# A change to a kernel

A Trainium2 kernel in Tile for eight cores. Each change is traced through the code before it is run; then its result is given, and at the end why.

## The inputs

From the reference program:

~~~python
kernel_name = 'mk_adj_resnorm_d2_adj_r2_9432c3'
~~~

The reference program's inputs, by name, type and shape, before any split over the cores:

~~~text
x: bfloat16 [5120, 64]
adj: bfloat16 [5120, 5120]
L0_gnn_W_u: bfloat16 [64, 64]
L0_gnn_diag_u: bfloat16 [2048]
L0_gnn_par_u: bfloat16 [2]
L0_gnn_W_i: bfloat16 [64, 64]
L0_gnn_diag_i: bfloat16 [3072]
L0_gnn_par_i: bfloat16 [2]
L0_gnn_ln_gamma: bfloat16 [64]
L0_gnn_ln_beta: bfloat16 [64]
L1_gnn_W: bfloat16 [64, 64]
L1_gnn_b: bfloat16 [64]
~~~

## The kernel

This version passes the check below.

~~~python
from concourse import bass, mybir
BF = mybir.dt.bfloat16
F32 = mybir.dt.float32
ALU = mybir.AluOpType
ACTF = mybir.ActivationFunctionType
ENG = mybir.EngineType
AX = mybir.AxisListType
SHARD = ("core_a", "core_b", "hbm")
GROUPS = [list(range(8))]
EPS = 1e-5
PIECES = ((0, 1), (2, 3), (4,))
G1 = 384
def input_shard_spec():
    return {"x": (SHARD, None), "adj": (None, SHARD)}
def cols(ap, a):
    return ap[:, a:512:4] if a < 4 else ap[:, 512:640]
def kernel(tc, ins, outs):
    nc = tc.nc
    V, S, T, P, Y = nc.vector, nc.scalar, nc.tensor, nc.gpsimd, nc.sync
    out = outs[0]
    adj = ins["adj"]
    with (
        tc.sbuf_pool(name="big", bufs=1) as big,
        tc.sbuf_pool(name="work", bufs=1) as wk,
        tc.psum_pool(name="ps", bufs=1) as ps,
    ):
        A = big.tile([128, 40, 640], BF, name="A")
        AT = big.tile([128, 5, 40, 128], BF, name="AT")
        eall = big.tile([128, 8, 5 * 65], BF, name="eall")
        recv = [big.tile([128, 8, len(pc) * 64], BF, name=f"recv{i}") for i, pc in enumerate(PIECES)]
        zall = [big.tile([128, 8, len(pc) * 64], BF, name=f"zall{i}") for i, pc in enumerate(PIECES)]
        gath = big.tile([128, 8, 320], BF, name="gath")
        def bank(n, shape, dt, name):
            return ps.tile(shape, dt, name=name, tag=f"b{n}")
        xb = wk.tile([128, 5, 64], BF, name="xb")
        d40 = wk.tile([40, 128], BF, name="d40")
        wui = wk.tile([128, 2, 64], BF, name="wui")
        par = wk.tile([128, 4], BF, name="par")
        gd = wk.tile([128, 2, 128], BF, name="gd")
        bb = wk.tile([128, 64], BF, name="bb")
        w1 = wk.tile([128, 128], BF, name="w1")
        def load(g, lo, hi):
            r0 = 640 * g
            Y.dma_start(
                out=A[:, 5 * g : 5 * g + 4, lo:hi],
                in_=adj[r0 : r0 + 512, lo:hi].rearrange("(p a) c -> p a c", a=4),
            )
            Y.dma_start(out=A[:, 5 * g + 4, lo:hi], in_=adj[r0 + 512 : r0 + 640, lo:hi])
        manual = tc.manual_schedule(engines={ENG.PE, ENG.DVE, ENG.Activation, ENG.SP, ENG.Pool})
        manual.__enter__()
        Y.dma_start(out=xb[:, 0:4, :], in_=ins["x"][0:512, :].rearrange("(p a) f -> p a f", a=4))
        S.dma_start(out=d40[0:16, :], in_=ins["L0_gnn_diag_u"][:].rearrange("(r p) -> r p", p=128))
        Y.dma_start(out=xb[:, 4, :], in_=ins["x"][512:640, :])
        S.dma_start(out=d40[16:40, :], in_=ins["L0_gnn_diag_i"][:].rearrange("(r p) -> r p", p=128))
        for g in range(3):
            load(g, 0, G1)
        S.preload_act_table(ACTF.Sqrt)
        P.memset(w1[:], 0.0)
        idx = wk.tile([128, 136], BF, name="idx")
        P.memset(idx[:], 1.0)
        P.affine_select(idx[:], idx[:], pattern=[[1, 136]], base=-8, channel_multiplier=-1,
                        compare_op=ALU.is_equal, fill=0.0)
        ident = idx[:, 8:136]
        for r in range(2):
            P.dma_start(out=wui[64 * r : 64 * r + 64, 0, :], in_=ins["L0_gnn_W_u"][:, :])
            P.dma_start(out=wui[64 * r : 64 * r + 64, 1, :], in_=ins["L0_gnn_W_i"][:, :])
        P.dma_start(out=par[:, 0:2], in_=ins["L0_gnn_par_u"][:].partition_broadcast(128))
        P.dma_start(out=par[:, 2:4], in_=ins["L0_gnn_par_i"][:].partition_broadcast(128))
        idd = wk.tile([40, 2, 40], BF, name="idd")
        P.memset(idd[:], 0.0)
        P.tensor_copy(idd[0:16, 0, :], ident[0:16, 0:40])
        P.tensor_tensor(idd[:, 1, :], ident[0:40, 0:40], idd[:, 0, :], ALU.subtract)
        for r in range(2):
            P.dma_start(out=w1[64 * r : 64 * r + 64, 64 * r : 64 * r + 64], in_=ins["L1_gnn_W"][:, :])
        for i, n in enumerate(("L0_gnn_ln_gamma", "L0_gnn_ln_beta")):
            P.dma_start(out=gd[:, i, 0:64], in_=ins[n][:].partition_broadcast(128))
        P.dma_start(out=bb[:], in_=ins["L1_gnn_b"][:].partition_broadcast(128))
        epsc = wk.tile([128, 1], F32, name="epsc")
        P.memset(epsc[:], EPS)
        cb = wk.tile([128, 128], BF, name="cb")
        om = wk.tile([128, 2], BF, name="om")
        P.memset(cb[:], 0.0)
        P.memset(cb[0:64, 0:64], -1.0 / 64)
        P.memset(cb[64:128, 64:128], -1.0 / 64)
        P.tensor_tensor(cb[:], cb[:], ident, ALU.add)
        P.memset(om[:], 0.0)
        P.memset(om[0:64, 0:1], 1.0)
        P.memset(om[64:128, 1:2], 1.0)
        vpid = nc.vector.partition_id()
        np_ = len(PIECES)
        with tc.collective(
            replica_groups=GROUPS,
            shared_outs=[eall[:], *[r[:] for r in recv], *[z[:] for z in zall], gath[:]],
            sems=3 + 2 * np_,
        ) as cc:
            sem_e, sem_g, sem_h, sem_z = cc.sems[0], cc.sems[1:3], cc.sems[3 : 3 + np_], cc.sems[3 + np_ : 3 + 2 * np_]
            xm = wk.tile([128, 5], F32, name="xm")
            V.tensor_reduce(xm[:], xb[:], AX.X, ALU.add)
            V.tensor_scalar(xm[:], xm[:], 1.0 / 64, None, ALU.mult)
            xc = wk.tile([128, 5, 64], F32, name="xc")
            V.tensor_tensor(xc[:], xb[:], xm[:].unsqueeze(2).to_broadcast([128, 5, 64]), ALU.subtract)
            eown = wk.tile([128, 5, 65], BF, name="eown")
            V.memset(eown[:, :, 64:65], 1.0)
            pxx = bank(2, [128, 3, 128], BF, "pxx")
            for q in range(3):
                n = 128 if q < 2 else 64
                T.transpose(pxx[0:n, q, :], xb[:].rearrange("p a f -> p (a f)")[:, 128 * q : 128 * q + n], ident)
            xt = wk.tile([128, 3, 128], BF, name="xt")
            V.tensor_copy(xt[:, 0:2, :], pxx[:, 0:2, :])
            V.tensor_copy(xt[0:64, 2, :], pxx[0:64, 2, :])
            wsum = wk.tile([128, 2], F32, name="wsum")
            V.tensor_reduce(wsum[:], wui[:], AX.X, ALU.add)
            V.tensor_scalar(wsum[:], wsum[:], 1.0 / 64, None, ALU.mult)
            wc = wk.tile([128, 2, 64], BF, name="wc")
            V.tensor_tensor(wc[:], wui[:], wsum[:].unsqueeze(2).to_broadcast([128, 2, 64]), ALU.subtract)
            pd = bank(0, [128, 5, 2, 8], F32, "pd")
            for a in range(4):
                for r in range(4):
                    T.matmul(pd[32 * r : 32 * r + 32, a, :, :], lhsT=d40[:, a::4], rhs=idd[:, :, r:40:5],
                             start=True, stop=True, tile_position=(0, 32 * r), skip_group_check=True)
            T.matmul(pd[:, 4, :, :], lhsT=d40[:], rhs=idd[:, :, 4:40:5], start=True, stop=True, skip_group_check=True)
            py0 = bank(1, [128, 3, 128], F32, "py0")
            py1 = bank(3, [128, 2, 128], F32, "py1")
            yw = [(py0, py1)[a % 2][:, a // 2, :] for a in range(5)]
            for a in range(5):
                r = 64 * (a % 2)
                T.matmul(yw[a], lhsT=xt[r : r + 64, a // 2, :], rhs=wc[r : r + 64, :, :].rearrange("p i f -> p (i f)"),
                         start=True, stop=True, skip_group_check=True)
            pp = wk.tile([128, 2], F32, name="pp")
            V.tensor_tensor(pp[:], par[:, 0:4:2], par[:, 1:4:2], ALU.mult)
            dloc = wk.tile([128, 2, 5], F32, name="dloc")
            for i in range(2):
                V.tensor_scalar(dloc[:, i, :].unsqueeze(2), pd[:, :, i, bass.ds(vpid, 1)], pp[:, i : i + 1], None, ALU.mult)
            for a in range(5):
                V.scalar_tensor_tensor(xc[:, a, :], yw[a][:, 0:64], dloc[:, 0, a : a + 1], xc[:, a, :], ALU.mult, ALU.add)
            for a in range(5):
                V.scalar_tensor_tensor(eown[:, a, 0:64], yw[a][:, 64:128], dloc[:, 1, a : a + 1], xc[:, a, :], ALU.mult, ALU.add)
            inc = cc.remote_dma_broadcast_einops(
                eall[:], eown[:].rearrange("p a f -> p (a f)"), remote_sem=sem_e, repeat="R p f -> S p R f"
            )
            cc.wait_inc(sem_e, inc, acquire=[eall[:]])
            gate = wk.tile([1, 64], BF, name="gate")
            Y.dma_start(out=gate[:], in_=eown[0:1, 4, 0:64])
            for g in range(3, 8):
                load(g, 0, G1)
            for g in range(8):
                load(g, G1, 640)
            pt = bank(7, [128, 400], F32, "pt")
            evac = [0]
            def copy_out(dst, src):
                evac[0] += 1
                if evac[0] % 2:
                    V.tensor_copy(dst, src)
                else:
                    S.copy(dst, src)
            rot = [0]
            def transposes(cs, js, banks):
                tp = bank(banks[rot[0] % len(banks)], [128, len(cs), len(js), 128], BF, "tp")
                rot[0] += 1
                for ji, j in enumerate(js):
                    for ci, c in enumerate(cs):
                        T.transpose(tp[:, ci, ji, :], A[:, j, 128 * c : 128 * c + 128], ident)
                copy_out(AT[:, cs[0] : cs[-1] + 1, js[0] : js[-1] + 1, :], tp[:])
            first = [True]
            def pass1(cs, k):
                for a in range(5):
                    for c in cs:
                        T.matmul(
                            pt[:, 65 * c : 65 * c + 65], lhsT=A[:, 5 * k + a, 128 * c : 128 * c + 128],
                            rhs=eall[:, k, 65 * a : 65 * a + 65],
                            start=first[0], stop=(k == 7 and a == 4), skip_group_check=True,
                        )
                        first[0] = False
            C1, C2 = [0, 1, 2], [3, 4]
            LAG = 3
            allb = [4, 5, 6, 2, 0, 1, 3]
            def params():
                P.tensor_copy(gd[:, :, 64:128], gd[:, :, 0:64])
                pg = bank(0, [128, 2, 128], BF, "pg")
                for i in range(2):
                    T.transpose(pg[:, i, :], gd[:, i, :], ident)
                gcol = wk.tile([128, 1], F32, name="gcol")
                V.tensor_copy(gcol[:], pg[:, 0, 0:1])
                bth = wk.tile([128, 128], BF, name="bth")
                V.tensor_scalar(bth[:], pg[:, 1, :], 0.5, None, ALU.mult)
                cb2 = wk.tile([128, 128], BF, name="cb2")
                P.tensor_scalar(cb2[:], cb[:], 2.0, None, ALU.mult)
                pcw = bank(1, [128, 128], F32, "pcw")
                T.matmul(pcw[:], lhsT=cb[:], rhs=w1[:], start=True, stop=True)
                cw2 = wk.tile([128, 128], BF, name="cw2")
                V.tensor_scalar(cw2[:], pcw[:], 2.0, None, ALU.mult)
                r1 = wk.tile([128, 2, 65], BF, name="r1")
                V.tensor_scalar(r1[:, :, 0:64], pcw[:].rearrange("p (a f) -> p a f", a=2), gcol[:, 0:1], None, ALU.mult)
                P.tensor_scalar(r1[:, :, 64:65], om[:].unsqueeze(2), gcol[:, 0:1], None, ALU.mult)
                r2 = wk.tile([128, 2, 2], BF, name="r2")
                P.tensor_copy(r2[:, :, 0:1], om[:].unsqueeze(2))
                P.tensor_scalar(r2[:, :, 1:2], om[:].unsqueeze(2), gcol[:, 0:1], gcol[:, 0:1], ALU.mult, ALU.mult)
                pX = bank(2, [128, 320], F32, "pX")
                pxc = bank(0, [128, 320], F32, "pxc")
                pgx = bank(3, [128, 3, 128], F32, "pgx")
                for q in range(3):
                    n = 128 if q < 2 else 64
                    for dst, rhs in ((pX, cw2), (pxc, cb2)):
                        T.matmul(dst[:, 128 * q : 128 * q + n], lhsT=xt[0:n, q, :], rhs=rhs[0:n, 0:n], start=True, stop=False)
                        T.matmul(dst[:, 128 * q : 128 * q + n], lhsT=bth[0:n, :], rhs=rhs[0:n, 0:n], start=False, stop=True)
                    T.matmul(pgx[0:n, q, :], lhsT=cb2[0:n, 0:n], rhs=xt[0:n, q, :], start=True, stop=False)
                    T.matmul(pgx[0:n, q, :], lhsT=cb2[0:n, 0:n], rhs=bth[0:n, :], start=False, stop=True)
                X = wk.tile([128, 5, 64], F32, name="X")
                S.copy(X[:].rearrange("p a f -> p (a f)"), pX[:])
                x2c = wk.tile([128, 5, 64], F32, name="x2c")
                S.copy(x2c[:].rearrange("p a f -> p (a f)"), pxc[:])
                sqx = wk.tile([128, 5, 64], F32, name="sqx")
                P.tensor_tensor(sqx[:], x2c[:], x2c[:], ALU.mult)
                gxt = wk.tile([128, 3, 128], F32, name="gxt")
                V.tensor_scalar(gxt[:, 0:2, :], pgx[:, 0:2, :], gcol[:, 0:1], None, ALU.mult)
                V.tensor_scalar(gxt[0:64, 2, :], pgx[0:64, 2, :], gcol[0:64, 0:1], None, ALU.mult)
                s5 = wk.tile([128, 5], F32, name="s5")
                V.tensor_reduce(s5[:], sqx[:], AX.X, ALU.add)
                sel = wk.tile([128, 896], BF, name="sel")
                P.memset(sel[:], 1.0)
                P.affine_select(sel[:], sel[:], pattern=[[1, 896]], base=-384, channel_multiplier=-1,
                                compare_op=ALU.is_equal, fill=0.0)
                return r1, r2, X, x2c, gxt, s5, sel
            for k in range(8):
                transposes(C1, [5 * k, 5 * k + 1], allb)
                transposes(C1, [5 * k + 2, 5 * k + 3], allb)
                transposes(C1, [5 * k + 4], allb)
                if k == 2:
                    r1, r2, X, x2c, gxt, s5, sel = params()
                if k >= LAG:
                    pass1(C1, k - LAG)
            for k in range(8 - LAG, 8):
                pass1(C1, k)
            t = wk.tile([128, 5, 64], BF, name="t")
            ptv = pt[:, 0:325].rearrange("p (c f) -> p c f", f=65)
            V.tensor_copy(t[:, 0:3, :], ptv[:, 0:3, 0:64])
            ph = [bank(a, [128, 8, 64], F32, f"ph{a}") for a in range(5)]
            opened = set()
            def pass2(a, k, cs, last):
                for c in cs:
                    T.matmul(ph[a][:, k, :], lhsT=AT[:, c, 5 * k + a, :], rhs=t[:, c, :],
                             start=(a not in opened), stop=(last and c == cs[-1]), skip_group_check=True)
                    opened.add(a)
            rot[0] = 0
            for k in range(8):
                transposes(C2, [5 * k, 5 * k + 1, 5 * k + 2], [5, 6])
                transposes(C2, [5 * k + 3, 5 * k + 4], [5, 6])
                if k >= 1:
                    pass1(C2, k - 1)
                for a in range(5):
                    pass2(a, k, C1, False)
            pass1(C2, 7)
            V.tensor_copy(t[:, 3:5, :], ptv[:, 3:5, 0:64])
            deg = wk.tile([128, 5], F32, name="deg")
            V.tensor_scalar(deg[:].unsqueeze(2), ptv[:, :, 64:65], 1.0, None, ALU.add)
            dsp = wk.tile([128, 5, 2], BF, name="dsp")
            for i, pc in enumerate(PIECES):
                nb = len(pc)
                hs = wk.tile([128, 8, nb, 64], BF, name=f"hs{i}")
                for ai, a in enumerate(pc):
                    for k in range(8):
                        pass2(a, k, C2, True)
                    if a % 2 == 0:
                        S.copy(hs[:, :, ai, :], ph[a][:])
                    else:
                        V.tensor_copy(hs[:, :, ai, :], ph[a][:])
                inc = cc.remote_dma_broadcast_einops(
                    recv[i][:], hs[:].rearrange("p k a f -> p k (a f)"), remote_sem=sem_h[i], rearrange="R p S f -> S p R f"
                )
                cc.wait_inc(sem_h[i], inc, acquire=[recv[i][:]])
            V.tensor_copy(dsp[:, :, 0], deg[:])
            V.tensor_tensor(dsp[:, :, 1], deg[:], dsp[:, :, 0], ALU.subtract)
            pdg = bank(5, [128, 4, 2], F32, "pdg")
            for a in range(4):
                for c in range(4):
                    o = 384 - 128 * c + a
                    T.matmul(pdg[:, a, :], lhsT=sel[:, o : o + 509 : 4], rhs=dsp[:, c, :],
                             start=(c == 0), stop=(c == 3), skip_group_check=True)
            degl = wk.tile([128, 5], F32, name="degl")
            V.tensor_reduce(degl[:, 0:4], pdg[:], AX.X, ALU.add)
            V.tensor_copy(degl[:, 4:5], deg[:, 4:5])
            pos = wk.tile([128, 5], F32, name="pos")
            V.tensor_scalar(pos[:], degl[:], 0.0, None, ALU.is_gt)
            dinv = wk.tile([128, 5], F32, name="dinv")
            V.tensor_scalar(dinv[:], degl[:], 1e-30, None, ALU.max)
            S.activation(dinv[:], dinv[:], ACTF.Sqrt)
            V.reciprocal(dinv[:], dinv[:])
            V.tensor_tensor(dinv[:], dinv[:], pos[:], ALU.mult)
            L = [dict() for _ in PIECES]
            def ln_a(i):
                d, pc = L[i], PIECES[i]
                n, q = 64 * len(pc), pc[0] // 2
                pht = bank((6, 5, 6)[i], [128, 128], F32, "pht")
                for s in range(8):
                    T.matmul(pht[0:n, :], lhsT=recv[i][:, s, :], rhs=ident, start=(s == 0), stop=(s == 7))
                d["sq"] = wk.tile([128, 128], BF, name=f"sq{i}")
                d["htb"] = wk.tile([128, 128], BF, name=f"htb{i}")
                d["hx"] = wk.tile([128, 128], BF, name=f"hx{i}")
                S.activation(d["sq"][0:n, :], pht[0:n, :], ACTF.Square)
                V.tensor_copy(d["htb"][0:n, :], pht[0:n, :])
                V.tensor_tensor(d["hx"][0:n, :], pht[0:n, :], gxt[0:n, q, :], ALU.mult)
            def ln_b(i):
                d, pc = L[i], PIECES[i]
                nb = len(pc)
                n, a0 = 64 * nb, pc[0]
                pst = bank((0, 1, 2)[i], [128, 2, 68], F32, "pst")
                T.matmul(pst[:, 0:nb, 65:67], lhsT=d["sq"][0:n, :], rhs=r2[0:n, 0:nb, :], start=True, stop=True, skip_group_check=True)
                T.matmul(pst[:, 0:nb, 0:65], lhsT=d["htb"][0:n, :], rhs=r1[0:n, 0:nb, :], start=False, stop=True, skip_group_check=True)
                T.matmul(pst[:, 0:nb, 67:68], lhsT=d["hx"][0:n, :], rhs=om[0:n, 0:nb].unsqueeze(2), start=False, stop=True, skip_group_check=True)
                st = d["st"] = wk.tile([128, 6, nb], F32, name=f"st{i}")
                rs1, rs2, m = st[:, 0, :], st[:, 1, :], st[:, 2, :]
                sv = pst[:, 0:nb, 64:68].rearrange("p a s -> p s a")
                S.activation(rs1, sv[:, 1, :], ACTF.Sqrt, bias=epsc[:, 0:1], scale=1.0 / 64)
                sm = d["sm"] = wk.tile([128, 4, nb], F32, name=f"sm{i}")
                V.tensor_copy(sm[:], sv)
                V.scalar_tensor_tensor(m, sm[:, 0, :], -1.0 / 64, sm[:, 0, :], ALU.mult, ALU.mult)
                V.tensor_tensor(m, m, sm[:, 2, :], ALU.add)
                V.reciprocal(rs1, rs1)
                V.tensor_tensor(m, m, rs1, ALU.mult)
                V.scalar_tensor_tensor(m, sm[:, 3, :], 2.0, m, ALU.mult, ALU.add)
                V.tensor_tensor(m, m, rs1, ALU.mult)
                V.tensor_tensor(m, m, s5[:, a0 : a0 + nb], ALU.add)
                S.activation(rs2, m, ACTF.Sqrt, bias=epsc[:, 0:1], scale=1.0 / 64)
                yv = d["yv"] = wk.tile([128, nb, 64], F32, name=f"yv{i}")
                for ai in range(nb):
                    V.scalar_tensor_tensor(yv[:, ai, :], pst[:, ai, 0:64], st[:, 0, ai : ai + 1], X[:, a0 + ai, :],
                                           ALU.mult, ALU.add)
            def ln_c(i):
                d, pc = L[i], PIECES[i]
                nb, a0 = len(pc), pc[0]
                st = d["st"]
                rs2, m = st[:, 1, :], st[:, 2, :]
                V.reciprocal(rs2, rs2)
                V.tensor_tensor(m, rs2, dinv[:, a0 : a0 + nb], ALU.mult)
                z = d["z"] = wk.tile([128, nb, 64], BF, name=f"z{i}")
                V.tensor_tensor(z[:], d["yv"][:], m.unsqueeze(2).to_broadcast([128, nb, 64]), ALU.mult)
                inc = cc.remote_dma_broadcast_einops(
                    zall[i][:], z[:].rearrange("p a f -> p (a f)"), remote_sem=sem_z[i], repeat="R p f -> S p R f"
                )
                cc.wait_inc(sem_z[i], inc, acquire=[zall[i][:]])
            def hrow(i):
                nb = len(PIECES[i])
                phr = L[i]["phr"] = bank((5, 6, 7)[i], [128, nb, 64], F32, "phr")
                for s in range(8):
                    T.matmul(phr[:], lhsT=ident, rhs=recv[i][:, s, :].rearrange("p (a f) -> p a f", f=64),
                             start=(s == 0), stop=(s == 7))
            def resid(i):
                d, pc = L[i], PIECES[i]
                nb, a0 = len(pc), pc[0]
                st, sm = d["st"], d["sm"]
                V.scalar_tensor_tensor(st[:, 3, :], sm[:, 0, :], -1.0 / 64, st[:, 0, :], ALU.mult, ALU.mult)
                hg = wk.tile([128, nb, 64], F32, name=f"hg{i}")
                V.tensor_tensor(hg[:], d["phr"][:], gd[:, 0:1, 0:64].to_broadcast([128, nb, 64]), ALU.mult)
                x1 = d["x1"] = wk.tile([128, nb, 64], F32, name=f"x1{i}")
                for ai in range(nb):
                    V.scalar_tensor_tensor(hg[:, ai, :], hg[:, ai, :], st[:, 0, ai : ai + 1], x2c[:, a0 + ai, :],
                                           ALU.mult, ALU.add)
                    V.tensor_scalar(x1[:, ai, :], hg[:, ai, :], st[:, 3, ai : ai + 1], st[:, 1, ai : ai + 1], ALU.add, ALU.mult)
            ln_a(0)
            ln_b(0)
            ln_a(1)
            ln_c(0)
            ln_b(1)
            ln_a(2)
            ln_c(1)
            ln_b(2)
            ln_c(2)
            hrow(0)
            hrow(1)
            py = [bank((3, 4, 0, 1, 2)[c], [128, 64], F32, f"py{c}") for c in range(5)]
            def own(i):
                for ai, a in enumerate(PIECES[i]):
                    T.matmul(py[a][:], lhsT=ident, rhs=L[i]["z"][:, ai, :], start=True, stop=False, skip_group_check=True)
            def pass3(i, c, k, last):
                for ai, a in enumerate(PIECES[i]):
                    T.matmul(py[c][:], lhsT=cols(A[:, 5 * k + a, :], c), rhs=zall[i][:, k, 64 * ai : 64 * ai + 64],
                             start=False, stop=(last and ai == len(PIECES[i]) - 1), skip_group_check=True)
            for i in range(np_):
                own(i)
            hrow(2)
            for i in range(np_):
                resid(i)
            for k in range(8):
                for c in range(5):
                    pass3(0, c, k, False)
            fin = wk.tile([128, 5, 64], BF, name="fin")
            fs = wk.tile([128, 4, 5], F32, name="fs")
            us = {}
            def fin_a(a):
                i = next(i for i, pc in enumerate(PIECES) if a in pc)
                u = us[a] = wk.tile([128, 64], F32, name=f"u{a}")
                V.scalar_tensor_tensor(u[:], py[a][:], dinv[:, a : a + 1], bb[:], ALU.mult, ALU.add)
                V.scalar_tensor_tensor(u[:], u[:], 0.0, L[i]["x1"][:, a - PIECES[i][0], :], ALU.max, ALU.add,
                                       accum_out=fs[:, 0, a : a + 1])
                V.tensor_scalar(fs[:, 1, a : a + 1], fs[:, 0, a : a + 1], -1.0 / 64, None, ALU.mult)
                w = wk.tile([128, 64], F32, name=f"w{a}")
                S.activation(w[:], u[:], ACTF.Square, bias=fs[:, 1, a : a + 1], accum_out=fs[:, 2, a : a + 1])
                S.activation(fs[:, 3, a : a + 1], fs[:, 2, a : a + 1], ACTF.Sqrt, bias=epsc[:, 0:1], scale=1.0 / 64)
            def fin_b(a):
                V.reciprocal(fs[:, 3, a : a + 1], fs[:, 3, a : a + 1])
                V.tensor_scalar(fin[:, a, :], us[a][:], fs[:, 1, a : a + 1], fs[:, 3, a : a + 1], ALU.add, ALU.mult)
            def gather(lo, hi, sem):
                inc = cc.remote_dma_broadcast_einops(
                    gath[:, :, 64 * lo : 64 * hi], fin[:, lo:hi, :].rearrange("p a f -> p (a f)"),
                    remote_sem=sem, repeat="R p f -> S p R f",
                )
                cc.wait_inc(sem, inc, acquire=[gath[:]])
            for c in range(5):
                for i in range(1, np_):
                    for k in range(8):
                        pass3(i, c, k, i == np_ - 1 and k == 7)
                fin_a(c)
                if c >= 1:
                    fin_b(c - 1)
            fin_b(4)
            gather(0, 3, sem_g[0])
            gather(3, 5, sem_g[1])
        ov = out[:, :].rearrange("(k n) f -> k n f", k=8)
        Y.dma_start(
            out=ov[:, 0:512, :].rearrange("k (p a) f -> p k (a f)", a=4),
            in_=gath[:, :, 0:256],
        )
        S.dma_start(out=ov[:, 512:640, :].rearrange("k p f -> p k f"), in_=gath[:, :, 256:320])
        manual.__exit__(None, None, None)
~~~

## The check

Each version is built for the chip and then run in the instruction-level simulator with its race detector on. The run must end, and the outputs must be finite and agree with the reference within bounds. A version can fail by a data race, a semaphore race, a deadlock, NaN or inf, wrong values, a read of memory that it has not written, or a refusal by the build. The simulator fills memory that was never written with NaN and refuses most reads of bytes that still belong to an earlier tile. Tile gives a tile its slot at its first write; tiles of one tag take their slots in the order in which the code first writes them, while other ready work may be reordered; a deadlock over slots is found when the kernel is built.

## Change 1, to the kernel above

~~~diff
--- before.py
+++ after.py
@@ -29,7 +29,7 @@
         eall = big.tile([128, 8, 5 * 65], BF, name="eall")
         recv = [big.tile([128, 8, len(pc) * 64], BF, name=f"recv{i}") for i, pc in enumerate(PIECES)]
         zall = [big.tile([128, 8, len(pc) * 64], BF, name=f"zall{i}") for i, pc in enumerate(PIECES)]
-        gath = big.tile([128, 8, 320], BF, name="gath")
+        gath = [big.tile([128, 8, n], BF, name=f"gath{i}") for i, n in enumerate((256, 64))]
         def bank(n, shape, dt, name):
             return ps.tile(shape, dt, name=name, tag=f"b{n}")
         xb = wk.tile([128, 5, 64], BF, name="xb")
@@ -52,24 +52,23 @@
         S.dma_start(out=d40[0:16, :], in_=ins["L0_gnn_diag_u"][:].rearrange("(r p) -> r p", p=128))
         Y.dma_start(out=xb[:, 4, :], in_=ins["x"][512:640, :])
         S.dma_start(out=d40[16:40, :], in_=ins["L0_gnn_diag_i"][:].rearrange("(r p) -> r p", p=128))
-        for g in range(3):
+        for g in range(4):
             load(g, 0, G1)
         S.preload_act_table(ACTF.Sqrt)
-        P.memset(w1[:], 0.0)
+        P.dma_start(out=wui[0:64, 0, :], in_=ins["L0_gnn_W_u"][:, :])
+        P.dma_start(out=wui[0:64, 1, :], in_=ins["L0_gnn_W_i"][:, :])
         idx = wk.tile([128, 136], BF, name="idx")
         P.memset(idx[:], 1.0)
         P.affine_select(idx[:], idx[:], pattern=[[1, 136]], base=-8, channel_multiplier=-1,
                         compare_op=ALU.is_equal, fill=0.0)
         ident = idx[:, 8:136]
-        for r in range(2):
-            P.dma_start(out=wui[64 * r : 64 * r + 64, 0, :], in_=ins["L0_gnn_W_u"][:, :])
-            P.dma_start(out=wui[64 * r : 64 * r + 64, 1, :], in_=ins["L0_gnn_W_i"][:, :])
         P.dma_start(out=par[:, 0:2], in_=ins["L0_gnn_par_u"][:].partition_broadcast(128))
         P.dma_start(out=par[:, 2:4], in_=ins["L0_gnn_par_i"][:].partition_broadcast(128))
         idd = wk.tile([40, 2, 40], BF, name="idd")
         P.memset(idd[:], 0.0)
         P.tensor_copy(idd[0:16, 0, :], ident[0:16, 0:40])
         P.tensor_tensor(idd[:, 1, :], ident[0:40, 0:40], idd[:, 0, :], ALU.subtract)
+        P.memset(w1[:], 0.0)
         for r in range(2):
             P.dma_start(out=w1[64 * r : 64 * r + 64, 64 * r : 64 * r + 64], in_=ins["L1_gnn_W"][:, :])
         for i, n in enumerate(("L0_gnn_ln_gamma", "L0_gnn_ln_beta")):
@@ -86,62 +85,69 @@
         P.memset(om[:], 0.0)
         P.memset(om[0:64, 0:1], 1.0)
         P.memset(om[64:128, 1:2], 1.0)
+        om2 = wk.tile([128, 2], BF, name="om2")
+        P.tensor_scalar(om2[:], om[:], 2.0, None, ALU.mult)
+        junk = wk.tile([128, 512], BF, name="junk")
+        V.memset(junk[:], 0.0)
+        def warm(n):
+            for _ in range(n):
+                T.matmul(bank(7, [128, 512], F32, "pj")[:], lhsT=junk[:, 0:128], rhs=junk[:], start=True, stop=True)
         vpid = nc.vector.partition_id()
         np_ = len(PIECES)
         with tc.collective(
             replica_groups=GROUPS,
-            shared_outs=[eall[:], *[r[:] for r in recv], *[z[:] for z in zall], gath[:]],
+            shared_outs=[eall[:], *[r[:] for r in recv], *[z[:] for z in zall], *[g[:] for g in gath]],
             sems=3 + 2 * np_,
         ) as cc:
             sem_e, sem_g, sem_h, sem_z = cc.sems[0], cc.sems[1:3], cc.sems[3 : 3 + np_], cc.sems[3 + np_ : 3 + 2 * np_]
+            warm(5)
+            pxx = bank(2, [64, 5, 128], BF, "pxx")
+            for a in range(5):
+                T.transpose(pxx[:, a, :], xb[:, a, :], ident)
+            xt5 = wk.tile([64, 5, 128], BF, name="xt5")
+            V.tensor_copy(xt5[:], pxx[:])
             xm = wk.tile([128, 5], F32, name="xm")
             V.tensor_reduce(xm[:], xb[:], AX.X, ALU.add)
+            wsum = wk.tile([64, 2], F32, name="wsum")
+            V.tensor_reduce(wsum[:], wui[0:64], AX.X, ALU.add)
             V.tensor_scalar(xm[:], xm[:], 1.0 / 64, None, ALU.mult)
+            V.tensor_scalar(wsum[:], wsum[:], 1.0 / 64, None, ALU.mult)
+            pp = wk.tile([128, 2], F32, name="pp")
+            V.tensor_tensor(pp[:], par[:, 0:4:2], par[:, 1:4:2], ALU.mult)
+            wc = wk.tile([64, 2, 64], BF, name="wc")
+            V.tensor_tensor(wc[:], wui[0:64], wsum[:].unsqueeze(2).to_broadcast([64, 2, 64]), ALU.subtract)
             xc = wk.tile([128, 5, 64], F32, name="xc")
             V.tensor_tensor(xc[:], xb[:], xm[:].unsqueeze(2).to_broadcast([128, 5, 64]), ALU.subtract)
             eown = wk.tile([128, 5, 65], BF, name="eown")
             V.memset(eown[:, :, 64:65], 1.0)
-            pxx = bank(2, [128, 3, 128], BF, "pxx")
-            for q in range(3):
-                n = 128 if q < 2 else 64
-                T.transpose(pxx[0:n, q, :], xb[:].rearrange("p a f -> p (a f)")[:, 128 * q : 128 * q + n], ident)
-            xt = wk.tile([128, 3, 128], BF, name="xt")
-            V.tensor_copy(xt[:, 0:2, :], pxx[:, 0:2, :])
-            V.tensor_copy(xt[0:64, 2, :], pxx[0:64, 2, :])
-            wsum = wk.tile([128, 2], F32, name="wsum")
-            V.tensor_reduce(wsum[:], wui[:], AX.X, ALU.add)
-            V.tensor_scalar(wsum[:], wsum[:], 1.0 / 64, None, ALU.mult)
-            wc = wk.tile([128, 2, 64], BF, name="wc")
-            V.tensor_tensor(wc[:], wui[:], wsum[:].unsqueeze(2).to_broadcast([128, 2, 64]), ALU.subtract)
             pd = bank(0, [128, 5, 2, 8], F32, "pd")
             for a in range(4):
                 for r in range(4):
                     T.matmul(pd[32 * r : 32 * r + 32, a, :, :], lhsT=d40[:, a::4], rhs=idd[:, :, r:40:5],
                              start=True, stop=True, tile_position=(0, 32 * r), skip_group_check=True)
             T.matmul(pd[:, 4, :, :], lhsT=d40[:], rhs=idd[:, :, 4:40:5], start=True, stop=True, skip_group_check=True)
-            py0 = bank(1, [128, 3, 128], F32, "py0")
-            py1 = bank(3, [128, 2, 128], F32, "py1")
-            yw = [(py0, py1)[a % 2][:, a // 2, :] for a in range(5)]
+            yw4 = bank(1, [128, 4, 128], F32, "yw4")
+            yw1 = bank(3, [128, 128], F32, "yw1")
+            yw = [yw4[:, 0, :], yw4[:, 1, :], yw4[:, 2, :], yw4[:, 3, :], yw1[:]]
             for a in range(5):
-                r = 64 * (a % 2)
-                T.matmul(yw[a], lhsT=xt[r : r + 64, a // 2, :], rhs=wc[r : r + 64, :, :].rearrange("p i f -> p (i f)"),
+                T.matmul(yw[a], lhsT=xt5[:, a, :], rhs=wc[:].rearrange("p i f -> p (i f)"),
                          start=True, stop=True, skip_group_check=True)
-            pp = wk.tile([128, 2], F32, name="pp")
-            V.tensor_tensor(pp[:], par[:, 0:4:2], par[:, 1:4:2], ALU.mult)
             dloc = wk.tile([128, 2, 5], F32, name="dloc")
             for i in range(2):
                 V.tensor_scalar(dloc[:, i, :].unsqueeze(2), pd[:, :, i, bass.ds(vpid, 1)], pp[:, i : i + 1], None, ALU.mult)
+            yu = wk.tile([128, 5, 64], F32, name="yu")
             for a in range(5):
-                V.scalar_tensor_tensor(xc[:, a, :], yw[a][:, 0:64], dloc[:, 0, a : a + 1], xc[:, a, :], ALU.mult, ALU.add)
+                S.activation(yu[:, a, :], yw[a][:, 0:64], ACTF.Copy, scale=dloc[:, 0, a : a + 1])
             for a in range(5):
-                V.scalar_tensor_tensor(eown[:, a, 0:64], yw[a][:, 64:128], dloc[:, 1, a : a + 1], xc[:, a, :], ALU.mult, ALU.add)
+                V.scalar_tensor_tensor(xc[:, a, :], yw[a][:, 64:128], dloc[:, 1, a : a + 1], xc[:, a, :], ALU.mult, ALU.add)
+            V.tensor_tensor(eown[:, :, 0:64], yu[:], xc[:], ALU.add)
             inc = cc.remote_dma_broadcast_einops(
                 eall[:], eown[:].rearrange("p a f -> p (a f)"), remote_sem=sem_e, repeat="R p f -> S p R f"
             )
             cc.wait_inc(sem_e, inc, acquire=[eall[:]])
             gate = wk.tile([1, 64], BF, name="gate")
             Y.dma_start(out=gate[:], in_=eown[0:1, 4, 0:64])
-            for g in range(3, 8):
+            for g in range(4, 8):
                 load(g, 0, G1)
             for g in range(8):
                 load(g, G1, 640)
@@ -195,6 +201,13 @@
                 r2 = wk.tile([128, 2, 2], BF, name="r2")
                 P.tensor_copy(r2[:, :, 0:1], om[:].unsqueeze(2))
                 P.tensor_scalar(r2[:, :, 1:2], om[:].unsqueeze(2), gcol[:, 0:1], gcol[:, 0:1], ALU.mult, ALU.mult)
+                pxp = bank(1, [128, 3, 128], BF, "pxp")
+                for q in range(3):
+                    n = 128 if q < 2 else 64
+                    T.transpose(pxp[0:n, q, :], xb[:].rearrange("p a f -> p (a f)")[:, 128 * q : 128 * q + n], ident)
+                xt = wk.tile([128, 3, 128], BF, name="xt")
+                V.tensor_copy(xt[:, 0:2, :], pxp[:, 0:2, :])
+                V.tensor_copy(xt[0:64, 2, :], pxp[0:64, 2, :])
                 pX = bank(2, [128, 320], F32, "pX")
                 pxc = bank(0, [128, 320], F32, "pxc")
                 pgx = bank(3, [128, 3, 128], F32, "pgx")
@@ -225,7 +238,8 @@
                 transposes(C1, [5 * k, 5 * k + 1], allb)
                 transposes(C1, [5 * k + 2, 5 * k + 3], allb)
                 transposes(C1, [5 * k + 4], allb)
-                if k == 2:
+                warm(1)
+                if k == 1:
                     r1, r2, X, x2c, gxt, s5, sel = params()
                 if k >= LAG:
                     pass1(C1, k - LAG)
@@ -296,44 +310,41 @@
                 d["sq"] = wk.tile([128, 128], BF, name=f"sq{i}")
                 d["htb"] = wk.tile([128, 128], BF, name=f"htb{i}")
                 d["hx"] = wk.tile([128, 128], BF, name=f"hx{i}")
+                S.copy(d["htb"][0:n, :], pht[0:n, :])
                 S.activation(d["sq"][0:n, :], pht[0:n, :], ACTF.Square)
-                V.tensor_copy(d["htb"][0:n, :], pht[0:n, :])
                 V.tensor_tensor(d["hx"][0:n, :], pht[0:n, :], gxt[0:n, q, :], ALU.mult)
             def ln_b(i):
                 d, pc = L[i], PIECES[i]
                 nb = len(pc)
                 n, a0 = 64 * nb, pc[0]
                 pst = bank((0, 1, 2)[i], [128, 2, 68], F32, "pst")
-                T.matmul(pst[:, 0:nb, 65:67], lhsT=d["sq"][0:n, :], rhs=r2[0:n, 0:nb, :], start=True, stop=True, skip_group_check=True)
-                T.matmul(pst[:, 0:nb, 0:65], lhsT=d["htb"][0:n, :], rhs=r1[0:n, 0:nb, :], start=False, stop=True, skip_group_check=True)
-                T.matmul(pst[:, 0:nb, 67:68], lhsT=d["hx"][0:n, :], rhs=om[0:n, 0:nb].unsqueeze(2), start=False, stop=True, skip_group_check=True)
-                st = d["st"] = wk.tile([128, 6, nb], F32, name=f"st{i}")
-                rs1, rs2, m = st[:, 0, :], st[:, 1, :], st[:, 2, :]
-                sv = pst[:, 0:nb, 64:68].rearrange("p a s -> p s a")
-                S.activation(rs1, sv[:, 1, :], ACTF.Sqrt, bias=epsc[:, 0:1], scale=1.0 / 64)
-                sm = d["sm"] = wk.tile([128, 4, nb], F32, name=f"sm{i}")
-                V.tensor_copy(sm[:], sv)
-                V.scalar_tensor_tensor(m, sm[:, 0, :], -1.0 / 64, sm[:, 0, :], ALU.mult, ALU.mult)
-                V.tensor_tensor(m, m, sm[:, 2, :], ALU.add)
-                V.reciprocal(rs1, rs1)
-                V.tensor_tensor(m, m, rs1, ALU.mult)
-                V.scalar_tensor_tensor(m, sm[:, 3, :], 2.0, m, ALU.mult, ALU.add)
-                V.tensor_tensor(m, m, rs1, ALU.mult)
-                V.tensor_tensor(m, m, s5[:, a0 : a0 + nb], ALU.add)
-                S.activation(rs2, m, ACTF.Sqrt, bias=epsc[:, 0:1], scale=1.0 / 64)
+                T.matmul(pst[:, 0:nb, 0:65], lhsT=d["htb"][0:n, :], rhs=r1[0:n, 0:nb, :], start=True, stop=True, skip_group_check=True)
+                T.matmul(pst[:, 0:nb, 67:68], lhsT=d["hx"][0:n, :], rhs=om2[0:n, 0:nb].unsqueeze(2), start=False, stop=True, skip_group_check=True)
+                T.matmul(pst[:, 0:nb, 65:67], lhsT=d["sq"][0:n, :], rhs=r2[0:n, 0:nb, :], start=False, stop=True, skip_group_check=True)
+                st = d["st"] = wk.tile([128, 4, nb], F32, name=f"st{i}")
+                m = st[:, 2, :]
+                S.activation(st[:, 0, :], pst[:, 0:nb, 65], ACTF.Sqrt, bias=epsc[:, 0:1], scale=1.0 / 64)
+                sm = d["sm"] = wk.tile([128, nb, 4], F32, name=f"sm{i}")
+                V.tensor_copy(sm[:], pst[:, 0:nb, 64:68])
+                V.scalar_tensor_tensor(m, sm[:, :, 0], -1.0 / 64, sm[:, :, 0], ALU.mult, ALU.mult)
+                V.tensor_tensor(m, m, sm[:, :, 2], ALU.add)
+                for ai in range(nb):
+                    V.scalar_tensor_tensor(m[:, ai : ai + 1], m[:, ai : ai + 1], st[:, 0, ai : ai + 1], sm[:, ai, 3:4], ALU.divide, ALU.add)
+                for ai in range(nb):
+                    V.scalar_tensor_tensor(m[:, ai : ai + 1], m[:, ai : ai + 1], st[:, 0, ai : ai + 1], s5[:, a0 + ai : a0 + ai + 1], ALU.divide, ALU.add)
+                S.activation(st[:, 1, :], m, ACTF.Sqrt, bias=epsc[:, 0:1], scale=1.0 / 64)
                 yv = d["yv"] = wk.tile([128, nb, 64], F32, name=f"yv{i}")
                 for ai in range(nb):
                     V.scalar_tensor_tensor(yv[:, ai, :], pst[:, ai, 0:64], st[:, 0, ai : ai + 1], X[:, a0 + ai, :],
-                                           ALU.mult, ALU.add)
+                                           ALU.divide, ALU.add)
             def ln_c(i):
                 d, pc = L[i], PIECES[i]
                 nb, a0 = len(pc), pc[0]
                 st = d["st"]
-                rs2, m = st[:, 1, :], st[:, 2, :]
-                V.reciprocal(rs2, rs2)
-                V.tensor_tensor(m, rs2, dinv[:, a0 : a0 + nb], ALU.mult)
                 z = d["z"] = wk.tile([128, nb, 64], BF, name=f"z{i}")
-                V.tensor_tensor(z[:], d["yv"][:], m.unsqueeze(2).to_broadcast([128, nb, 64]), ALU.mult)
+                for ai in range(nb):
+                    V.tensor_scalar(z[:, ai, :], d["yv"][:, ai, :], st[:, 1, ai : ai + 1], dinv[:, a0 + ai : a0 + ai + 1],
+                                    ALU.divide, ALU.mult)
                 inc = cc.remote_dma_broadcast_einops(
                     zall[i][:], z[:].rearrange("p a f -> p (a f)"), remote_sem=sem_z[i], repeat="R p f -> S p R f"
                 )
@@ -348,14 +359,15 @@
                 d, pc = L[i], PIECES[i]
                 nb, a0 = len(pc), pc[0]
                 st, sm = d["st"], d["sm"]
-                V.scalar_tensor_tensor(st[:, 3, :], sm[:, 0, :], -1.0 / 64, st[:, 0, :], ALU.mult, ALU.mult)
                 hg = wk.tile([128, nb, 64], F32, name=f"hg{i}")
                 V.tensor_tensor(hg[:], d["phr"][:], gd[:, 0:1, 0:64].to_broadcast([128, nb, 64]), ALU.mult)
+                V.scalar_tensor_tensor(st[:, 3, :], sm[:, :, 0], -1.0 / 64, st[:, 0, :], ALU.mult, ALU.divide)
                 x1 = d["x1"] = wk.tile([128, nb, 64], F32, name=f"x1{i}")
                 for ai in range(nb):
                     V.scalar_tensor_tensor(hg[:, ai, :], hg[:, ai, :], st[:, 0, ai : ai + 1], x2c[:, a0 + ai, :],
-                                           ALU.mult, ALU.add)
-                    V.tensor_scalar(x1[:, ai, :], hg[:, ai, :], st[:, 3, ai : ai + 1], st[:, 1, ai : ai + 1], ALU.add, ALU.mult)
+                                           ALU.divide, ALU.add)
+                for ai in range(nb):
+                    V.tensor_scalar(x1[:, ai, :], hg[:, ai, :], st[:, 3, ai : ai + 1], st[:, 1, ai : ai + 1], ALU.add, ALU.divide)
             ln_a(0)
             ln_b(0)
             ln_a(1)
@@ -397,14 +409,14 @@
                 S.activation(w[:], u[:], ACTF.Square, bias=fs[:, 1, a : a + 1], accum_out=fs[:, 2, a : a + 1])
                 S.activation(fs[:, 3, a : a + 1], fs[:, 2, a : a + 1], ACTF.Sqrt, bias=epsc[:, 0:1], scale=1.0 / 64)
             def fin_b(a):
-                V.reciprocal(fs[:, 3, a : a + 1], fs[:, 3, a : a + 1])
-                V.tensor_scalar(fin[:, a, :], us[a][:], fs[:, 1, a : a + 1], fs[:, 3, a : a + 1], ALU.add, ALU.mult)
-            def gather(lo, hi, sem):
+                V.tensor_scalar(fin[:, a, :], us[a][:], fs[:, 1, a : a + 1], fs[:, 3, a : a + 1], ALU.add, ALU.divide)
+            ov = out[:, :].rearrange("(k n) f -> k n f", k=8)
+            def gather(i):
+                src = (fin[:, 0:4, :], fin[:, 4:5, :])[i]
                 inc = cc.remote_dma_broadcast_einops(
-                    gath[:, :, 64 * lo : 64 * hi], fin[:, lo:hi, :].rearrange("p a f -> p (a f)"),
-                    remote_sem=sem, repeat="R p f -> S p R f",
+                    gath[i][:], src.rearrange("p a f -> p (a f)"), remote_sem=sem_g[i], repeat="R p f -> S p R f"
                 )
-                cc.wait_inc(sem, inc, acquire=[gath[:]])
+                cc.wait_inc(sem_g[i], inc, acquire=[gath[i][:]])
             for c in range(5):
                 for i in range(1, np_):
                     for k in range(8):
@@ -413,12 +425,8 @@
                 if c >= 1:
                     fin_b(c - 1)
             fin_b(4)
-            gather(0, 3, sem_g[0])
-            gather(3, 5, sem_g[1])
-        ov = out[:, :].rearrange("(k n) f -> k n f", k=8)
-        Y.dma_start(
-            out=ov[:, 0:512, :].rearrange("k (p a) f -> p k (a f)", a=4),
-            in_=gath[:, :, 0:256],
-        )
-        S.dma_start(out=ov[:, 512:640, :].rearrange("k p f -> p k f"), in_=gath[:, :, 256:320])
+            gather(0)
+            gather(1)
+            Y.dma_start(out=ov[:, 0:512, :].rearrange("k (p a) f -> p k (a f)", a=4), in_=gath[0][:])
+            S.dma_start(out=ov[:, 512:640, :].rearrange("k p f -> p k f"), in_=gath[1][:])
         manual.__exit__(None, None, None)
~~~

### Trace

1. Hunks in diff order.
 - `gath` becomes two tiles of 256 and 64 columns. `load` runs for four groups early. `wui` is loaded only on partitions 0-63, and the `w1` memset moves down.
 - New are `om2`, `junk` and `warm(n)`, which writes a fresh tile `pj` under tag `b7`. `shared_outs` lists both gathers.
 - The opening uses `warm(5)`, `pxx` [64,5,128] in `b2`, `xt5`, a 64-row `wc`, `yw4` in `b1`, `yw1` in `b3`, and `yu` from ScalarE.
 - `params` gains `pxp` in `b1` and its own `xt`. The first `k` loop gains `warm(1)`, and `params` moves to k == 1.
 - `ln_a` moves a copy to ScalarE. `ln_b` reorders its three matmuls. The reciprocals become `ALU.divide`, in `resid` and `fin_b` too.
 - `gather` takes an index, and the output DMAs move inside the collective block.

2. Gather split. Does the output read bytes that nobody fills? `gath[0]` takes `fin[:, 0:4, :]`, 4 × 64 = 256 columns; `gath[1]` takes `fin[:, 4:5, :]`, 64 columns. Each has its own semaphore and its `wait_inc(... acquire=[gath[i][:]])` ahead of the output DMA that reads it. Shapes and names agree, and the moved `ov` is defined before its use.

3. Early inputs. `wui[0:64]` is read by the reduce and by the `wc` subtract, both restricted to rows 0-63, and the two Pool DMAs write exactly these rows. `w1` still gets its memset before its two block DMAs, and its reader is in `params`. The fourth `load` fills disjoint columns and rows of `A`; the later range starts at 4, so no group is loaded twice or missed.

4. Opening arithmetic. `pxx` needs 5 × 128 × 2 = 1280 bytes, within a 2 KiB bank; `yw4` needs 4 × 128 × 4 = 2048, exactly one. `xt5[:, a, :]` has 64 contraction rows, as does `wc`. Formerly `eown` was x-centred plus the u term plus the i term; now `yu` carries the u term, `xc` gets the i term, and the sum goes to `eown`. Same value. `eown[:, :, 64:65]` still gets its ones.
 Could ScalarE's read of `yw4` meet VectorE's in one bank? The Trainium skill's PSUM page says two engines in one bank and quadrant collide, while Tile orders accesses of different engines to one bank within a tensor. `yw4` is one tensor, so the pair is serialised.

5. `params` at k == 1. `xt` is no longer made in the opening; who writes it? `pxp` is transposed from `xb`, and two copies fill `xt[:, 0:2, :]` and `xt[0:64, 2, :]`, before the `pX`, `pxc` and `pgx` matmuls. The q = 2 users take `xt[0:64, 2, :]` only. `pxp` follows `pcw` in `b1`; `pcw`'s readers `cw2` and `r1` are both coded before it, so the slot frees without needing later work.

6. `ln_b`. The first matmul now writes columns 0:65 with `start=True`, clearing the bank's bits; columns 67 and 65:67 follow with `start=False` onto clear bits and overwrite, as the Trainium skill's PSUM page states. Columns are disjoint. With s = sqrt(var), the old m was ((−mean term + sm2)/s + 2·sm3)/s + s5; now `om2` doubles `hx`'s column, and two divides give the same. `st[:, 0, :]` now holds s itself, and `yv`, `hg` and `st[:, 3, :]` divide by it; `z`, `x1` and `fin` divide by `st[:, 1]` or `fs[:, 3]`. No leftover multiply is found. `st` has four rows, and index 3 is the highest used.

7. `warm` and tag `b7`. The pool is `bufs=1`, so `b7` has one slot. Who else uses it? `pt = bank(7, [128, 400], F32, "pt")`, and much later `phr` for i = 2. `pt` takes the slot at its first write, not at its `tile()` line.
 Opening: `warm(5)` makes five `pj` tiles in turn. Each has one matmul as its only accessor and is released after it, so these close.
 First loop, with `LAG = 3`:
 - k = 0, 1, 2: `warm(1)` writes a `pj`; `pass1` is not called, so `pt` has not taken the slot. Each is released.
 - k = 3: `warm(1)` writes a `pj`, then `pass1(C1, 0)` makes the first write to `pt`. `pt` now holds `b7`.
 - k = 4: `warm(1)` stands ahead of `pass1(C1, 1)` and has no condition on k. Its `pj` needs `b7`.

8. Can `pt` be released before the k = 4 `pj`? Its later accessors are `pass1(C1, 1)` through `pass1(C1, 7)`, the copy `V.tensor_copy(t[:, 0:3, :], ptv[:, 0:3, 0:64])`, all of `pass1(C2, ...)`, the second `t` copy, and the `deg` read of `ptv[:, :, 64:65]`. All stand after that `warm(1)` in the code.
 Would another order rescue it? The kernel opens `tc.manual_schedule` with `ENG.PE` among its engines, so the TensorE stream is given by the code: the k = 4 junk matmul sits before `pass1(C1, 1)`. The junk matmul waits for the release of `pt`; that release waits for `pass1` matmuls queued behind it on TensorE. The cycle is closed. `pt` cannot move behind the `pj` tiles of k = 4 to 7 either, because tiles of one tag are first written in code order and `pt`'s first write is at k = 3.

9. Remaining places. `junk` is zeroed by VectorE before TensorE reads it, and `om2` follows `om`'s writes on Pool, with Tile tracking both. Growth in SBUF is about 1 KiB for `junk` and 1.3 KiB for each of `yu` and `xt5`, small beside the tiles already held.

10. Weighing. The arithmetic changes and moved reads close. The slot cycle on `b7` depends on no timing, being fixed by code order and one slot, and should be met when the kernel is built, before any simulated value exists. The only doubt is whether the manual schedule would let the later junk matmuls slide behind `pt`'s last reader, which its name and the listed engine speak against. The forecast is a deadlock over the slot of `b7` at the k = 4 `warm(1)`.

Verdict before the run: it deadlocks (chance of passing: 4 in 100).

### Result

The version deadlocked.

~~~text
concourse.bass_interp.DeadlockException: Deadlock detected!
Tile pj_464 (needed by I-465, InstMatmult from kernel.py::94) is waiting for a slot of tag 'b7' of pool 'ps' (bufs=1); all of that tag's slots are held by pt_273.
If the tiles on a line above must be live at the same time, raise bufs= for their tag or give some of them another tag.
Core 0, ins I-466, InstMatmult from kernel.py::174 deadlocked waiting for instruction I-465, InstMatmult from kernel.py::94 to start in instruction I-466
Core 0, ins I-467, InstMatmult from kernel.py::174 deadlocked waiting for instruction I-466, InstMatmult from kernel.py::174 to start in instruction I-467
Core 0, ins I-468, InstMatmult from kernel.py::174 deadlocked waiting for instruction I-466, InstMatmult from kernel.py::174 to start in instruction I-468
Core 0, ins I-470, InstMatmult from kernel.py::174 deadlocked waiting for instruction I-469, InstMatmult from kernels/tile_own_38
~~~

## Trying a fix

Steps 7 and 8 found it: `pj_464`, needed by junk matmul I-465, wants tag `b7` (bufs=1), held by `pt_273`; I-466 waits behind I-465. `warm` needs a slot free of `pt`; the bank next in `allb` serves and keeps all eight loop warm-ups, unlike a limit on `k`.

~~~diff
--- before.py
+++ after.py
@@ -90,7 +90,7 @@
         junk = wk.tile([128, 512], BF, name="junk")
         V.memset(junk[:], 0.0)
-        def warm(n):
+        def warm(n, b=7):
             for _ in range(n):
-                T.matmul(bank(7, [128, 512], F32, "pj")[:], lhsT=junk[:, 0:128], rhs=junk[:], start=True, stop=True)
+                T.matmul(bank(b, [128, 512], F32, "pj")[:], lhsT=junk[:, 0:128], rhs=junk[:], start=True, stop=True)
         vpid = nc.vector.partition_id()
         np_ = len(PIECES)
@@ -239,5 +239,5 @@
                 transposes(C1, [5 * k + 2, 5 * k + 3], allb)
                 transposes(C1, [5 * k + 4], allb)
-                warm(1)
+                warm(1, allb[rot[0] % len(allb)])
                 if k == 1:
                     r1, r2, X, x2c, gxt, s5, sel = params()
~~~

In the loop `pj` takes the bank that the next `tp` would take. Its earlier holder's readers are all coded before it, and `pj` closes after one matmul, so `b7` stays with `pt` and no cycle remains. At k == 1 the bank is 3, freed by the readers of `yw1` before `pgx` needs it. PSUM stays at eight banks. The remaining risk is a fault in the divides or the moved reads, which the simulator has not reached. Chance of passing: 87 in 100.

The patched version stopped with an error in the simulator.

~~~text
concourse.bass_interp.WorkerFailure: Worker process crashed during simulation: 1 (exit code 1), 2 (exit code 1), 3 (exit code 1), 5 (exit code 1), 8 (exit code 1)
Worker 1 raised NotImplementedError: DVE TensorScalarPtr wait:S[DVE_88]>=64 out=[dt.float32@st0_1105_set+4:[[8, 128], [1, 1]]] in=[dt.float32@st0_1105_set+4:[[8, 128], [1, 1]], dt.float32@st0_1105_set:[[8, 128], [1, 1]], dt.float32@sm0_1107_set+3:[[8, 128], [1, 1]]] op0=AluOpType.divide reverse0=False op1=AluOpType.add reverse1=False apply_transpose=False is_tensor_scalar_addr=False is_scalar_tensor_tensor=True is_tensor_tensor_scan=False negate_second_output=False  update:S[DVE_88]++1 layer=timed_kernel: divide has no VectorE implementation on trn2 (neuron-cc rejects it); use GpSimd
(The other workers' errors are in this exception's `raised`, and on stderr.)
~~~

### A second try, on top of the first

The first try's fault is gone: the build no longer stops over `b7`. Another fault that it hid now shows. Worker 1 names a VectorE instruction with `op0` divide and `op1` add; its operands `st0_1105_set+4`, `+0` and `sm0_1107_set+3` are, with nb = 2, `m[:, 0:1]`, `st[:, 0, 0:1]` and `sm[:, 0, 3:4]`, so it is the first divide in `ln_b(0)`. The message says that divide has no VectorE implementation on trn2. Change 1 put it there in place of `V.reciprocal` and `ALU.mult`. The same slip stands in the second `m` line, `yv`, `z`, `st[:, 3, :]`, `hg`, `x1` and `fin`. The repair must supply reciprocals before these readers: one each for `st[:, 0, :]`, `st[:, 1, :]` and `fs[:, 3]`. GpSimd, which the message suggests, cannot read the PSUM input of `yv`. The other workers' errors are not printed.

~~~diff
--- before.py
+++ after.py
@@ -327,15 +327,16 @@
                 sm = d["sm"] = wk.tile([128, nb, 4], F32, name=f"sm{i}")
                 V.tensor_copy(sm[:], pst[:, 0:nb, 64:68])
+                V.reciprocal(st[:, 0, :], st[:, 0, :])
                 V.scalar_tensor_tensor(m, sm[:, :, 0], -1.0 / 64, sm[:, :, 0], ALU.mult, ALU.mult)
                 V.tensor_tensor(m, m, sm[:, :, 2], ALU.add)
                 for ai in range(nb):
-                    V.scalar_tensor_tensor(m[:, ai : ai + 1], m[:, ai : ai + 1], st[:, 0, ai : ai + 1], sm[:, ai, 3:4], ALU.divide, ALU.add)
-                for ai in range(nb):
-                    V.scalar_tensor_tensor(m[:, ai : ai + 1], m[:, ai : ai + 1], st[:, 0, ai : ai + 1], s5[:, a0 + ai : a0 + ai + 1], ALU.divide, ALU.add)
+                    V.scalar_tensor_tensor(m[:, ai : ai + 1], m[:, ai : ai + 1], st[:, 0, ai : ai + 1], sm[:, ai, 3:4], ALU.mult, ALU.add)
+                for ai in range(nb):
+                    V.scalar_tensor_tensor(m[:, ai : ai + 1], m[:, ai : ai + 1], st[:, 0, ai : ai + 1], s5[:, a0 + ai : a0 + ai + 1], ALU.mult, ALU.add)
                 S.activation(st[:, 1, :], m, ACTF.Sqrt, bias=epsc[:, 0:1], scale=1.0 / 64)
                 yv = d["yv"] = wk.tile([128, nb, 64], F32, name=f"yv{i}")
                 for ai in range(nb):
                     V.scalar_tensor_tensor(yv[:, ai, :], pst[:, ai, 0:64], st[:, 0, ai : ai + 1], X[:, a0 + ai, :],
-                                           ALU.divide, ALU.add)
+                                           ALU.mult, ALU.add)
             def ln_c(i):
                 d, pc = L[i], PIECES[i]
@@ -343,7 +344,8 @@
                 st = d["st"]
                 z = d["z"] = wk.tile([128, nb, 64], BF, name=f"z{i}")
+                V.reciprocal(st[:, 1, :], st[:, 1, :])
                 for ai in range(nb):
                     V.tensor_scalar(z[:, ai, :], d["yv"][:, ai, :], st[:, 1, ai : ai + 1], dinv[:, a0 + ai : a0 + ai + 1],
-                                    ALU.divide, ALU.mult)
+                                    ALU.mult, ALU.mult)
                 inc = cc.remote_dma_broadcast_einops(
                     zall[i][:], z[:].rearrange("p a f -> p (a f)"), remote_sem=sem_z[i], repeat="R p f -> S p R f"
@@ -362,11 +364,11 @@
                 hg = wk.tile([128, nb, 64], F32, name=f"hg{i}")
                 V.tensor_tensor(hg[:], d["phr"][:], gd[:, 0:1, 0:64].to_broadcast([128, nb, 64]), ALU.mult)
-                V.scalar_tensor_tensor(st[:, 3, :], sm[:, :, 0], -1.0 / 64, st[:, 0, :], ALU.mult, ALU.divide)
+                V.scalar_tensor_tensor(st[:, 3, :], sm[:, :, 0], -1.0 / 64, st[:, 0, :], ALU.mult, ALU.mult)
                 x1 = d["x1"] = wk.tile([128, nb, 64], F32, name=f"x1{i}")
                 for ai in range(nb):
                     V.scalar_tensor_tensor(hg[:, ai, :], hg[:, ai, :], st[:, 0, ai : ai + 1], x2c[:, a0 + ai, :],
-                                           ALU.divide, ALU.add)
-                for ai in range(nb):
-                    V.tensor_scalar(x1[:, ai, :], hg[:, ai, :], st[:, 3, ai : ai + 1], st[:, 1, ai : ai + 1], ALU.add, ALU.divide)
+                                           ALU.mult, ALU.add)
+                for ai in range(nb):
+                    V.tensor_scalar(x1[:, ai, :], hg[:, ai, :], st[:, 3, ai : ai + 1], st[:, 1, ai : ai + 1], ALU.add, ALU.mult)
             ln_a(0)
             ln_b(0)
@@ -410,5 +412,6 @@
                 S.activation(fs[:, 3, a : a + 1], fs[:, 2, a : a + 1], ACTF.Sqrt, bias=epsc[:, 0:1], scale=1.0 / 64)
             def fin_b(a):
-                V.tensor_scalar(fin[:, a, :], us[a][:], fs[:, 1, a : a + 1], fs[:, 3, a : a + 1], ALU.add, ALU.divide)
+                V.reciprocal(fs[:, 3, a : a + 1], fs[:, 3, a : a + 1])
+                V.tensor_scalar(fin[:, a, :], us[a][:], fs[:, 1, a : a + 1], fs[:, 3, a : a + 1], ALU.add, ALU.mult)
             ov = out[:, :].rearrange("(k n) f -> k n f", k=8)
             def gather(i):
~~~

No `ALU.divide` remains. Each divisor is inverted once, after its Sqrt and before every reader: `st[:, 0, :]` in `ln_b`, `st[:, 1, :]` in `ln_c`, which runs before `resid`, and `fs[:, 3]` in `fin_b`. With `om2` holding 2.0, `m` follows the old formula. No tile is added, so space and slots are unchanged. What remains is a fault in the gathers, in the output DMAs or among the unprinted errors; the five failing workers probably met the same divide. Chance of passing: 89 in 100.

The patched version passed the check.

The pass confirms both repairs together; apart from the site that the message names, no run tested a divide site alone, and the patched version was not run on a chip. The patch cures the slot cycle and the unsupported divide. It keeps all eight loop warm-ups and gives up the divides: reciprocals return in `ln_b`, `ln_c` and `fin_b`, with `ALU.mult` after them. The first try's sentence that in the loop `pj` takes the bank that the next `tp` would take does not hold at k == 7: there the bank is 2, whose next tile is `ph2`, since the second loop's `tp` tiles use banks 5 and 6. That `pj` too closes after its one matmul, so no cycle comes of it.

## Why change 1 failed

Two rules decide the case. The first comes from the stated check: Tile gives a tile its slot at its first write. In a pool with `bufs=1`, a tile that is still to be written or read keeps its tag's slot. If another tile of that tag has its first write ahead of work that this release needs, on an engine held to code order, each waits for the other. Before the change only `pt`, and after its last read `phr`, used `b7`, so nothing asked for the slot in between.

The second comes from the simulator's message on the first try: a VectorE instruction on trn2 has no divide, and neuron-cc rejects one. Before the change every such quotient was a `V.reciprocal` followed by `ALU.mult`, which VectorE has. Algebra that shows two forms equal does not show that the engine can execute both.

The slot cycle hid the second fault, because it stopped the version before any instruction's values were computed.

On a chip. The build stops while the instructions are being ordered, so no program exists and nothing reaches a chip.

The trace in hindsight. Steps 7 and 8 decided the first fault, and step 10's open doubt is settled: the later junk matmuls did not slide behind `pt`'s last reader.

Step 6 traced the values of the divides but did not ask whether VectorE has `ALU.divide`. The run after the first try showed that it has not, so step 10's "The arithmetic changes and moved reads close" held for the algebra and not for the instructions. The patched version's pass, with reciprocals in their place, bears out the rest of that arithmetic, the doubled `om2` and the new column order included.

Checked against the code, the 256 and 64 columns, the 1280 and 2048 bytes and the k values hold.

To carry over. When a change adds a tile under a PSUM tag already used by a long-lived accumulator in a one-slot pool, list each loop trip after the accumulator's first write and check that none asks for that tag ahead of work that the accumulator's release needs, on an engine held to code order. When a change swaps an ALU operation for another, check that the engine has the new one as well as that the values agree.
